# A change to a kernel

A Trainium2 kernel in raw Bass. Each change is traced through the code before it is run; then its result is given, and at the end why.

## The inputs

From the reference program:

~~~python
kernel_name = 'mk_gnn_resnorm_d4_gnn_r16_100e24'
~~~

The reference program's inputs, by name, type and shape:

~~~text
x: float32 [6250, 160]
src: int32 [100000]
dst: int32 [100000]
edge_attr_16: float32 [100000, 16]
edge_attr_3: float32 [100000, 3]
edge_attr_4: float32 [100000, 4]
edge_attr_64: float32 [100000, 64]
edge_attr_8: float32 [100000, 8]
node_vec1: float32 [6250, 1]
L0_gnn_ln1_w0: float32 [64]
L0_gnn_ln1_b0: float32 [64]
L0_gnn_ln1_w1: float32 [32]
L0_gnn_ln2_w0: float32 [64]
L0_gnn_ln2_b0: float32 [64]
L0_gnn_ln2_w1: float32 [32]
L0_gnn_msrc_ws: float32 [64, 64]
L0_gnn_msrc_wv: float32 [32, 32]
L0_gnn_mdst_ws: float32 [64, 64]
L0_gnn_mdst_bs: float32 [64]
L0_gnn_mdst_wv: float32 [32, 32]
L0_gnn_rw1: float32 [64, 64]
L0_gnn_rb1: float32 [64]
L0_gnn_rg1: float32 [64]
L0_gnn_rbe1: float32 [64]
L0_gnn_rw2: float32 [64, 64]
L0_gnn_rb2: float32 [64]
L0_gnn_rg2: float32 [64]
L0_gnn_rbe2: float32 [64]
L0_gnn_rw3: float32 [64, 224]
L0_gnn_roff: float32 [224]
L0_gnn_lin_ws: float32 [96, 128]
L0_gnn_lin_bs: float32 [128]
L0_gnn_lin_wv: float32 [128, 32]
L0_gnn_alpha_dot: float32 [8, 8]
L0_gnn_proj_ws: float32 [64, 64]
L0_gnn_proj_bs: float32 [64]
L0_gnn_proj_wv: float32 [32, 32]
L0_gnn_f1_ws: float32 [64, 192]
L0_gnn_f1_bs: float32 [192]
L0_gnn_f1_wv: float32 [32, 64]
L0_gnn_f2_ws: float32 [128, 64]
L0_gnn_f2_bs: float32 [64]
L0_gnn_f2_wv: float32 [64, 32]
L1_gnn_W_skip0: float32 [64, 96]
L1_gnn_W_skip1: float32 [32, 32]
L1_gnn_W_nl0: float32 [64, 64]
L1_gnn_W_nl1: float32 [32, 32]
L1_gnn_W_fc1: float32 [64, 64]
L1_gnn_W_fc2: float32 [64, 224]
L1_gnn_W_out_s: float32 [96, 96]
L1_gnn_W_out_v: float32 [128, 32]
L2_gnn_gamma_s: float32 [64]
L2_gnn_beta_s: float32 [64]
L2_gnn_gamma_v: float32 [32]
L2_gnn_Ws_src: float32 [64, 64]
L2_gnn_Wv_src: float32 [32, 32]
L2_gnn_Ws_dst: float32 [64, 64]
L2_gnn_Wv_dst: float32 [32, 32]
L2_gnn_W_rbf: float32 [16, 224]
L2_gnn_W_alpha: float32 [96, 64]
L2_gnn_alpha_dot: float32 [1, 4, 16]
L2_gnn_Ws_val: float32 [96, 64]
L2_gnn_Wv_val: float32 [128, 32]
L2_gnn_Wg: float32 [64, 32]
L2_gnn_w2_ss: float32 [64]
L2_gnn_w2_sv: float32 [64]
L2_gnn_w2_vs: float32 [32]
L2_gnn_w2_vv0: float32 [32]
L2_gnn_w2_vv1: float32 [32]
L2_gnn_Ws_vlin: float32 [96, 64]
L2_gnn_Wv_vlin: float32 [128, 32]
L2_gnn_Wps: float32 [64, 64]
L2_gnn_Wpv: float32 [32, 32]
L3_gnn_W_sc_s: float32 [64, 64]
L3_gnn_W_sc_v: float32 [32, 32]
L3_gnn_W1_s: float32 [64, 64]
L3_gnn_W1_v: float32 [32, 32]
L3_gnn_W2_s: float32 [96, 64]
L3_gnn_W2_v: float32 [96, 32]
L3_gnn_W3: float32 [96, 1]
L3_gnn_fcW1: float32 [8, 64]
L3_gnn_fcW2: float32 [64, 192]
~~~

## The kernel

This version passes the check below. Parts that the changes do not touch are left out, as marked.

~~~python
from contextlib import ExitStack
import numpy as np
import concourse.bass as bass
from concourse import mybir
F32 = mybir.dt.float32
I32 = mybir.dt.int32
ALU = mybir.AluOpType
ACT = mybir.ActivationFunctionType
AX = mybir.AxisListType
P = 128
N_NODES, N_EDGES = 6250, 100000
C0, C1 = 64, 32
C1V = 3 * C1
CX = C0 + C1V
G = 4
PAIRS = -(-N_NODES // (P * 2 * G))
NT = PAIRS * 2 * G
ET = 784
NPAD, EPAD = P * NT, P * ET
TM = 4
NM = ET // TM
# ... lines 22 to 26 left out
class Names:
# ... lines 28 to 33 left out
    def sb(self, name, shape, dt=F32):
        return self.ctx.enter_context(self.nc.sbuf_tensor(f"{self.tag}_{name}", shape, dt))
    def ps(self, name, shape):
        return self.ctx.enter_context(self.nc.psum_tensor(f"{self.tag}_{name}", shape, F32))
    def sem(self, name):
        if name not in self.sems:
            self.sems[name] = self.nc.alloc_semaphore(f"{self.tag}_{name}")
        return self.sems[name]
# ... lines 42 to 44 left out
def wait_apart(eng, sem, value, passed):
    if not isinstance(value, int):
        eng.wait_ge(sem, value)
        eng.sem_inc(passed, 1)
    elif value > 0:
        eng.wait_ge(sem, value)
def steps(eng, n_macros, last_skew, body):
# ... lines 52 to 55 left out
        def i_of(skew, more=0):
            i = n - skew
            return (i, i % 2, i // 2) if 0 <= i < n_macros + more else None
        return i_of
    def looped(j, s):
        def i_of(skew, more=0):
            u = (s - skew) % 2
            half = (s - skew - u) // 2
            return (j + half) * 2 + u, u, j + half
# ... lines 65 to 72 left out
def bcast(ap, axis, n):
    ap = ap.unsqueeze(axis)
    shape = list(ap.shape)
    shape[axis] = n
    return ap.to_broadcast(shape)
# ... lines 78 to 81 left out
def setup(nc, ctx, D):
    N = Names(nc, ctx, "w")
    W = {}
    loads = []
    def tile(name, shape, *parts, dt=F32):
        W[name] = N.sb(name, shape, dt)
        loads.extend((W[name], region, src) for region, src in parts)
# ... lines 89 to 91 left out
        r, c = src.shape
        tile(name, shape, *[((slice(a, a + r), slice(b, b + c)), src) for a, b in at])
    W["x"] = N.sb("x", [P, NT, CX])
    W["na"] = N.sb("na", [P, NT])
    W["ident"] = N.sb("ident", [P, P])
# ... lines 97 to 103 stand in the diff
    tile("l0_rw1", [65, 64], ((slice(0, 64), slice(0, 64)), D["L0_gnn_rw1"]), ((slice(64, 65), slice(0, 64)), row(D["L0_gnn_rb1"])))
    tile("l0_rw2", [P, 64], ((slice(64, P), slice(0, 64)), D["L0_gnn_rw2"]))
    blocks("l0_rb2", [1, 64 * TM], row(D["L0_gnn_rb2"]), [(0, 64 * k) for k in range(TM)])
    tile("l0_rw3", [65, 224], ((slice(0, 64), slice(0, 224)), D["L0_gnn_rw3"]), ((slice(64, 65), slice(0, 224)), row(D["L0_gnn_roff"])))
    for k in ("rg1", "rbe1"):
# ... lines 109 to 161 left out
    cleared = [k for k in W if k not in ("x", "na", "ident", "tri", "spare", "half", "norm", "unsorted")]
    with ExitStack() as inner:
        L = Names(nc, inner, "setup")
        filled, loaded, shaped, wiped = L.sem("filled"), L.sem("loaded"), L.sem("shaped"), L.sem("wiped")
        mean = L.sb("mean", [P, 3])
        block = inner.enter_context(nc.Block())
        dst, ends = L.sb("dst", [P, ET], I32), L.sb("ends", [1, 2, P], I32)
        falls, fall_sum, ends_fall = L.sb("falls", [P, ET]), L.sb("fall_sum", [P, 2]), L.sb("ends_fall", [1, P])
        psU = L.ps("psU", [1, 512])
        vec, vec_sq = L.sb("vec", [P, ET, 3]), L.sb("vec_sq", [P, ET, 3])
        @block.gpsimd
        def _(pool):
            nc.gpsimd.memset(W["ident"][:, :], 0.0).then_inc(filled, 1)
            nc.gpsimd.memset(W["tri"][:, :], 1.0).then_inc(filled, 1)
            nc.gpsimd.memset(W["half"][:, :], -0.5).then_inc(filled, 1)
# ... lines 177 to 180 left out
            nc.gpsimd.affine_select(out=W["tri"][:, :], in_=W["tri"][:, :], compare_op=ALU.is_gt, fill=0.0,
                                    base=0, pattern=[[-1, P]], channel_multiplier=1).then_inc(shaped, 1)
        @block.vector
        def _(dve):
            for k in cleared:
# ... lines 186 to 192 stand in the diff
                n += 1
# ... lines 194 to 199 stand in the diff
            dve.sem_inc(L.sem("falls"), 1)
            link(nc.vector.tensor_tensor(ends_fall[:, 0:P - 1], ends[:, 0, 1:P], ends[:, 1, 0:P - 1], ALU.is_lt))
            link(nc.vector.tensor_reduce(ends_fall[:, P - 1:P], ends_fall[:, 0:P - 1], AX.X, ALU.add))
            dve.wait_ge(L.sem("fall_count"), 1)
            link(nc.vector.tensor_tensor(ends_fall[:, 0:1], ends_fall[:, P - 1:P], psU[:, 0:1], ALU.add))
            link(nc.vector.tensor_scalar(W["unsorted"][:, :], ends_fall[:, 0:1], 1.0, None, ALU.min))
# ... lines 206 to 211 stand in the diff
                link(nc.vector.tensor_scalar(m, m, 1.0 / W[k].shape[1], None, ALU.mult))
                link(nc.vector.tensor_scalar(W[k][r, :], W[k][r, :], m, None, ALU.subtract))
            link(nc.vector.tensor_scalar(W["l0_adot"][:, :], W["l0_adot"][:, :], 0.4, None, ALU.mult))
            def scale(k, rows, cols, by):
                t = W[k][rows, cols]
                link(nc.vector.tensor_scalar(t, t, by, None, ALU.mult))
# ... lines 218 to 237 left out
            scale("l3_sc_s", A, A, 1.0 / 8)
            scale("l3_sc_v", A, A, 1.0 / float(np.sqrt(32.0)))
            scale("l3_w2_s", A, slice(0, 64), f)
            scale("l3_w2_s", A, slice(64, 65), 0.1 * f)
            scale("l3_w2_s", slice(64, 96), A, 1.0 / SQ3)
# ... lines 243 to 254 stand in the diff
        @block.tensor
        def _(pe):
            pe.wait_ge(L.sem("falls"), 1)
            nc.tensor.matmul(psU[:, 0:1], fall_sum[:, 0:1], fall_sum[:, 1:2], start=True, stop=True).then_inc(L.sem("fall_count"), 1)
        @block.scalar
        def _(act):
# ... lines 261 to 266 stand in the diff
    wb, wc, wx = vector[0:64, :], vector[64:96, :], vector[96:128, :]
    tile(tag + "_t0", [96, width], *[((slice(0, 96), slice(o, o + s.shape[1])), s) for s, o in scalar])
    tile(tag + "_x0", [128, 96], ((slice(96, 128), slice(0, 32)), wx))
    tile(tag + "_t1", [128, 128], ((slice(0, 32), slice(32, 64)), wx), ((slice(32, 64), slice(64, 96)), wx),
         ((slice(64, 128), slice(96, 128)), wb))
    tile(tag + "_t2", [96, 96], *[((slice(32 * d, 32 * d + 32), slice(32 * d, 32 * d + 32)), wc) for d in range(3)])
def clear(sp, zeros, acc, share, shares, done):
    flat = acc.rearrange("(p t) c -> p (t c)", p=P)
    width = flat.shape[1] // shares
    sp.dma_start(flat[:, bass.ds(share * width, width)], zeros[:, 0:width]).then_inc(done, 16)
    rest = flat.shape[1] - shares * width
    if isinstance(share, int) and share == 0 and rest:
        sp.dma_start(flat[:, shares * width:], zeros[:, 0:rest]).then_inc(done, 16)
F_A, F_D, F_X, F_B, F_C, F_W = 0, 64, 96, 192, 256, 384
def load_directions(nc, S, D, norm):
    vec, dirs = S.sb("vec", [P, ET, 3]), S.sb("dirs", [P, ET, 5])
    loaded, scaled = S.sem("vec_loaded"), S.sem("dirs")
    def sp_part(sp):
        sp.dma_start(vec[:, :, :], D["edge_attr_3"].rearrange("p (t c) -> p t c", c=3)).then_inc(loaded, 16)
    def dve_part(dve):
        dve.wait_ge(loaded, 16)
        nc.vector.tensor_tensor(dirs[:, :, 0:3], vec[:, :, :], bcast(norm[:, :], 2, 3), ALU.mult).then_inc(scaled, 1)
        nc.vector.tensor_tensor(dirs[:, :, 3:5], vec[:, :, 0:2], bcast(norm[:, :], 2, 2), ALU.mult).then_inc(scaled, 1)
# ... lines 290 to 293 left out
def dirs_of(dirs, i, a, b):
    return bcast(dirs[:, bass.ds(i * TM, TM), a:b], 3, C1)
def dve_cross(nc, dve, i, O, tmp, dirs, c0, x0, u0, S, tag):
# ... lines 297 to 300 left out
    tt = nc.vector.tensor_tensor
# ... lines 302 to 306 left out
    C = O[:, :, c0:c0 + C1V]
# ... lines 308 to 312 left out
def pe_linear(nc, pe, i, F, FT, psF, psO, W, w, scalars, ident, S, tag, free_f, free_o, between=None):
    turned, linear, moved = S.sem(tag + "_turned"), S.sem(tag + "_linear"), S.sem(tag + "_FT")
    passed = S.sem("pe_passed")
    c0, x0, u0 = scalars, scalars + C1V, scalars + 2 * C1V
# ... lines 317 to 321 left out
    def maps(k):
# ... lines 323 to 326 left out
        nc.tensor.matmul(o[:, x0:x0 + C1V], f[:, 0:P], W[w + "_x0"][:, :], start=True, stop=False, skip_group_check=True)
        nc.tensor.matmul(o[:, x0:x0 + P], f[:, P:2 * P], W[w + "_t1"][:, :], start=False, stop=True, skip_group_check=True)
        nc.tensor.matmul(o[:, c0:c0 + C1V], f[0:96, 2 * P:3 * P], W[w + "_t2"][:, :], start=True, stop=True,
# ... lines 330 to 340 left out
def act_linear(nc, act, i, FT, psF, O, psO, width, S, tag, between=None):
# ... lines 342 to 359 left out
def sp_indices(sp, i, u, j, ix, D, keys, S, used):
    wait_apart(sp, used[u], j * 16 * TM * len(keys), S.sem("sp_passed"))
    for n, k in enumerate(keys):
        sp.dma_start(ix[u][:, n, :], D[k][:, bass.ds(i * TM, TM)]).then_inc(S.sem(f"ix{u}"), 16)
def pool_gather(nc, pool, i, u, j, ix, tables, into, S, free):
# ... lines 365 to 367 left out
    for t in range(n):
        for k in range(TM):
            pool.indirect_dma_start(into[t][u][:, k, :], None, tables[t], bass.IndirectOffsetOnAxis(ix[u][:, t, k:k + 1], 0))\
# ... lines 371 to 377 left out
def sp_keys(sp, i, u, j, T, D, key, S):
    wait_apart(sp, S.sem("rows"), i - 1, S.sem("sp_passed"))
    sp.dma_start(T["kcol"][u][:, :], D[key][:, bass.ds(i * TM, TM)]).then_inc(S.sem(f"keys{u}"), 16)
    sp.dma_start(T["krow"][u][:, :, :], D[key + "_t"][bass.ds(i * TM, TM), :].partition_broadcast(P))\
# ... lines 382 to 415 left out
def pool_scatter(nc, pool, i, u, j, T, acc, S):
    passed = S.sem("pool_passed")
    wait_apart(pool, S.sem("rows"), i + 1, passed)
    for k in range(TM):
        wait_apart(pool, S.sem("sums"), i * TM + k + 1, passed)
        wait_apart(pool, S.sem(f"added{k}"), i * 16, passed)
        pool.indirect_dma_start(acc[k], bass.IndirectOffsetOnAxis(T["row"][u][:, k:k + 1], 0), T["sums"][u][:, k, :], None,
                                compute_op=ALU.add).then_inc(S.sem(f"added{k}"), 16)
def layer0_edges(nc, W, D, logits):
    LAG = 3
    WEIGHTS, PRODUCT, LINEAR, CROSS, LAST = 2 * LAG, 2 * LAG + 1, 2 * LAG + 2, 2 * LAG + 3, 2 * LAG + 4
    with ExitStack() as ctx:
        S = Names(nc, ctx, "e0")
        sem = S.sem
        dirs, sp_dirs, dve_dirs = load_directions(nc, S, D, W["norm"][0])
# ... lines 431 to 439 left out
        msg, prod, dot = S.sb("msg", [P, TM, CX]), S.sb("prod", [P, TM, C1V]), S.sb("dot", [P, TM, C1])
        F = pair("F", [P, TM, F_W])
        FT, tmp = S.sb("FT", [P, 2, F_W]), S.sb("tmp", [P, 3, TM, C1V])
# ... lines 443 to 449 left out
        def _(sp):
            sp_dirs(sp)
            def body(i_of):
                if m := i_of(0):
                    i, u, j = m
                    wait_apart(sp, sem("pre"), i - 1, sem("sp_passed"))
                    sp.dma_start(es[u][:, :], D["es64"][:, bass.ds(i * ME, ME)]).then_inc(sem(f"es{u}"), 16)
                if m := i_of(WEIGHTS - 1):
                    sp_indices(sp, *m, ix, D, ("src", "dst"), S, [sem("gathered0"), sem("gathered1")])
# ... lines 459 to 463 left out
                if m := i_of(LAST):
                    i, u, j = m
                    wait_apart(sp, sem("cross_done"), i + 1, sem("sp_passed"))
                    sp.dma_start(D["val"][:, bass.ds(i * TM, TM), :], O[u][:, :, 64:224]).then_inc(sem(f"stored{u}"), 16)
# ... lines 468 to 470 left out
            for layer, width in enumerate(ACC_W):
# ... lines 472 to 474 left out
        def _(pool):
            def body(i_of):
                if m := i_of(WEIGHTS):
                    pool_gather(nc, pool, *m, ix, (D["tab_src"], D["tab_dst"]), (gs, gd), S, (sem("msg"), m[0] - 1))
                if c := i_of(1, LAG):
# ... lines 480 to 482 left out
                    nc.gpsimd.tensor_tensor(rstd[u][:, :], var[u][:, :], W["half"][:, 0:2 * TM], ALU.pow).then_inc(sem("rstd"), 1)
            steps(pool, NM, LAST, body)
        @block.scalar
        def _(act):
            def body(i_of):
                if c := i_of(LAG, LAG):
                    j, u, _ = c
                    act.wait_ge(sem("turned_h"), j + 1)
                    wait(act, sem("pre"), min(j + LAG - 1, NM + LAG) if isinstance(j, int) else j + LAG - 1)
# ... lines 492 to 499 left out
                def hidden():
                    if c := i_of(0, LAG):
                        j, u, _ = c
                        act.wait_ge(sem("pre"), j + 1)
# ... lines 504 to 515 left out
        def _(pe):
            passed = sem("pe_passed")
            def body(i_of):
                def hidden():
                    if not (c := i_of(0, LAG)):
                        return
                    j, u, half = c
                    first, second = not isinstance(j, int) or j < NM, not isinstance(j, int) or j >= LAG
                    if first:
                        wait_apart(pe, sem(f"es{u}"), (half + 1) * 16, passed)
# ... lines 526 to 539 left out
                    last.then_inc(sem("pre"), 1)
# ... lines 541 to 565 left out
        def _(dve):
# ... lines 567 to 572 left out
            def body(i_of):
# ... lines 574 to 611 left out
                if m := i_of(LAST):
                    i, u, j = m
                    dve.wait_ge(sem("leaky_a"), 2 * i + 2)
                    dve.sem_inc(sem("dve_passed"), 1)
                    nc.vector.tensor_reduce(logits[:, bass.ds(i * TM, TM), :], xb[:, :, :].rearrange("p t (h a) -> p t h a", a=8),
# ... lines 617 to 622 left out
def dve_products(nc, dve, i, psW, msg, msg0, prod, dot, F, r, S, ready, free, ready0=None):
    tt = nc.vector.tensor_tensor
# ... lines 625 to 632 left out
    tt(F[:, :, F_B:F_B + C0], psW[:, :, 64:128], msg[:, :, 0:C0], ALU.mult)
    tt(comp(F[:, :, F_X:F_X + C1V]), bcast(psW[:, :, 192:224], 2, 3), v, ALU.mult)
    if ready0:
        dve.wait_ge(*ready0)
    tt(F[:, :, F_A:F_A + C0], psW[:, :, 0:64], msg0[:, :, 0:C0], ALU.mult)
    tt(comp(F[:, :, F_C:F_C + C1V]), bcast(psW[:, :, 128:160], 2, 3), v0, ALU.mult)
    dve.wait_ge(S.sem("dot"), i + 1)
    tt(F[:, :, F_D:F_D + C1], psW[:, :, 160:192], dot[:, :, :], ALU.mult).then_inc(S.sem("products"), 1)
def sorted_maxima(nc, W, D, logits, probs, H, tag):
    with ExitStack() as ctx:
        S = Names(nc, ctx, tag)
        dst, gap = S.sb("dst", [P, ET], I32), S.sb("gap", [P, ET + 1])
        ends = S.sb("ends", [H, 2, P], I32)
        link = S.sb("link", [H, P + 1])
# ... lines 647 to 651 left out
        best = S.sb("best", [P, ET, H])
        psC, psR = S.ps("psC", [P, 512]), S.ps("psR", [P, 512])
        sem = S.sem
        block = ctx.enter_context(nc.Block())
        @block.sync
        def _(sp):
            sp.dma_start(dst[:, :], D["dst"]).then_inc(sem("dst"), 16)
            sp.dma_start(ends[:, 0, :], D["dst_t"][0, :].partition_broadcast(H)).then_inc(sem("ends"), 16)
            sp.dma_start(ends[:, 1, :], D["dst_t"][ET - 1, :].partition_broadcast(H)).then_inc(sem("ends"), 16)
# ... lines 661 to 668 left out
        def _(dve):
# ... lines 670 to 677 left out
            dve.wait_ge(sem("dst"), 16)
            dve.wait_ge(sem("ends"), 32)
# ... lines 680 to 701 left out
            for backward in (False, True):
# ... lines 703 to 710 left out
                dve.sem_inc(sem("edge"), 1)
# ... lines 712 to 721 left out
def unsorted_maxima(nc, W, D, logits, probs, H, tag):
    with ExitStack() as ctx:
        S = Names(nc, ctx, tag)
        sem = S.sem
# ... lines 726 to 736 left out
        L = len(stages)
        block = ctx.enter_context(nc.Block())
        def at(eng, name, i):
            eng.wait_ge(step, 1 + i * L + stages.index(name))
        def unsorted(eng):
            return eng.If(eng.value_load(W["unsorted"][0:1, 0:1], min_val=0, max_val=1) == 1)
        def again(eng, i):
            eng.wait_ge(step, 1 + NM * L + i)
        @block.sync
        def _(sp):
            with unsorted(sp):
# ... lines 748 to 751 left out
                sp.sem_inc(step, 1)
                with sp.Fori(0, NM) as i:
                    wait_apart(sp, step, 1 + i * L, sem("sp_passed"))
                    sp.dma_start(kcol[:, :], D["dst"][:, bass.ds(i * TM, TM)]).then_inc(key, 16)
                    sp.dma_start(krow[:, :, :], D["dst_t"][bass.ds(i * TM, TM), :].partition_broadcast(P)).then_inc(key, 16)
                with sp.Fori(0, NM) as i:
                    wait_apart(sp, step, 1 + NM * L + i, sem("sp_passed"))
                    sp.dma_start(kcol[:, :], D["dst"][:, bass.ds(i * TM, TM)]).then_inc(sem("again"), 16)
        @block.tensor
        def _(pe):
            passed = sem("pe_passed")
            with unsorted(pe):
                with pe.Fori(0, NM) as i:
                    wait_apart(pe, step, 1 + i * L + stages.index("turn"), passed)
# ... lines 766 to 768 left out
                    for k in range(TM):
                        wait_apart(pe, step, 1 + i * L + stages.index(f"spread{k}"), passed)
# ... lines 771 to 780 left out
        def _(pool):
            passed = sem("pool_passed")
            with unsorted(pool):
                with pool.Fori(0, NM) as i:
                    wait_apart(pool, key, (i + 1) * 32, passed)
                    wait_apart(pool, step, 1 + i * L + stages.index("same"), passed)
                    for k in range(TM):
                        pool.indirect_dma_start(old[:, k, :], None, D["max"][H][k], bass.IndirectOffsetOnAxis(kcol[:, k:k + 1], 0)).then_inc(got, 16)
                    wait_apart(pool, step, 1 + i * L + stages.index("put"), passed)
                    for k in range(TM):
                        pool.indirect_dma_start(D["max"][H][k], bass.IndirectOffsetOnAxis(row[:, k:k + 1], 0), old[:, k, :], None).then_inc(put, 16)
                    wait_apart(pool, put, (i + 1) * 16 * TM, passed)
                    pool.sem_inc(step, 1)
                with pool.Fori(0, NM) as i:
                    wait_apart(pool, sem("again"), (i + 1) * 16, passed)
                    for n in range(TM):
                        for k in range(TM):
                            pool.indirect_dma_start(found[:, n, k, :], None, D["max"][H][n], bass.IndirectOffsetOnAxis(kcol[:, k:k + 1], 0))\
                                .then_inc(sem("found"), 16)
        @block.vector
        def _(dve):
            tt, ts = nc.vector.tensor_tensor, nc.vector.tensor_scalar
            inner = sem("inner")
            with unsorted(dve):
                nc.vector.tensor_copy(pick[:, :, :], bcast(W["ident"][0:H, 0:H], 2, P)).then_inc(inner, 1)
                nc.vector.memset(low[:, :], NBIG).then_inc(sem("low"), 1)
                with dve.Fori(0, NM) as i:
# ... lines 808 to 814 left out
                    nc.vector.tensor_copy(lt[:, :, :], logits[:, bass.ds(i * TM, TM), :]).then_inc(step, 1)
# ... lines 816 to 818 left out
                    dve.sem_inc(sem("dve_passed"), 1)
# ... lines 820 to 827 left out
                    dve.sem_inc(step, 1)
# ... lines 829 to 837 left out
                with dve.Fori(0, NM) as i:
                    dve.wait_ge(sem("found"), (i + 1) * 16 * TM * TM)
                    tt(found[:, 0:2, :, :], found[:, 0:2, :, :], found[:, 2:4, :, :], ALU.max).then_inc(sem("half"), 1)
                    dve.wait_ge(sem("half"), i + 1)
                    tt(probs[:, bass.ds(i * TM, TM), :], found[:, 0, :, :], found[:, 1, :, :], ALU.max).then_inc(step, 1)
def softmax_weights(nc, W, logits, probs, H, tag):
    with ExitStack() as ctx:
        S = Names(nc, ctx, tag)
        sem = S.sem
        best, power = S.sb("best", [P, ET, H]), S.sb("power", [P, ET, H], I32)
        block = ctx.enter_context(nc.Block())
        chunks = [slice(a, a + ET // 4) for a in range(0, ET, ET // 4)]
        @block.scalar
        def _(act):
            for n, c in enumerate(chunks):
# ... lines 853 to 855 left out
        def _(dve):
# ... lines 857 to 865 left out
            for n_chunk, c in enumerate(chunks):
# ... lines 867 to 874 left out
            for n_chunk, c in enumerate(chunks):
# ... lines 876 to 878 left out
                then(nc.vector.reciprocal(x, x))
                then(nc.vector.scalar_tensor_tensor(out=x, in0=t, scalar=1.0, in1=x, op0=ALU.add, op1=ALU.mult))
                then(tt(x, x, power[:, c, :].bitcast(F32), ALU.mult))
def attention_sums(nc, W, D, probs, layer, H, tag):
# ... lines 883 to 885 left out
    with ExitStack() as ctx:
        S = Names(nc, ctx, tag)
# ... lines 888 to 893 left out
        sem = S.sem
        LAST = 2
        block = ctx.enter_context(nc.Block())
        @block.sync
        def _(sp):
            def body(i_of):
                if m := i_of(0):
                    i, u, j = m
                    wait_apart(sp, sem("weighted"), i - 1, S.sem("sp_passed"))
                    sp.dma_start(val[u][:, :, :], D["val"][:, bass.ds(i * TM, TM), :]).then_inc(sem(f"val{u}"), 16)
                    sp_keys(sp, i, u, j, T, D, "dst", S)
            steps(sp, NM, LAST, body)
        @block.vector
        def _(dve):
            tt = nc.vector.tensor_tensor
            def body(i_of):
                if m := i_of(1):
                    i, u, j = m
                    wait(dve, sem("weighted"), i - 1)
                    nc.vector.tensor_copy(pb[u][:, :, :], probs[:, bass.ds(i * TM, TM), :]).then_inc(sem("pb"), 1)
# ... lines 914 to 946 left out
def convolution_edges(nc, W, D, layer, gather_by, sum_by, tag):
# ... lines 948 to 952 left out
    with ExitStack() as ctx:
        S = Names(nc, ctx, tag)
        if cross:
            dirs, sp_dirs, dve_dirs = load_directions(nc, S, D, W["norm"][1])
            Y = lambda i, a, b: dirs_of(dirs, i, a, b)
        else:
            y = S.sb("y", [P, ET, 4])
            Y = lambda i, a, b: bcast(y[:, bass.ds(i * TM, TM), 1 + a:1 + b], 3, C1)
# ... lines 961 to 966 left out
        prod, dot, bs = S.sb("prod", [P, TM, C1V]), S.sb("dot", [P, TM, C1]), S.sb("bs", [P, TM, C0])
        xw, tmp = S.sb("xw", [P, TM, C1V]), S.sb("tmp", [P, TM, C1V])
# ... lines 969 to 972 left out
        sem = S.sem
        LAST = 3
# ... lines 975 to 977 left out
        def _(sp):
# ... lines 979 to 982 left out
            def body(i_of):
                if m := i_of(0):
                    i, u, j = m
                    wait_apart(sp, sem("pre"), i - 1, S.sem("sp_passed"))
                    sp.dma_start(es[u][:, :], source[0:kin, bass.ds(i * ME, ME)]).then_inc(sem(f"es{u}"), 16)
# ... lines 988 to 1001 left out
        def _(pe):
            passed = sem("pe_passed")
            def body(i_of):
                if m := i_of(0):
# ... lines 1006 to 1008 left out
                    nc.tensor.matmul(psH[:, :], W[f"l{layer}_fc1"][:, :], es[u][:, :], start=True, stop=True).then_inc(sem("pre"), 1)
# ... lines 1010 to 1021 left out
        def _(act):
            if not cross:
                act.wait_ge(sem("y"), 16)
            def body(i_of):
                if m := i_of(0):
                    i, u, j = m
                    act.wait_ge(sem("pre"), i + 1)
# ... lines 1029 to 1035 left out
        def _(dve):
# ... lines 1037 to 1041 left out
            def body(i_of):
                if m := i_of(1):
# ... lines 1044 to 1052 left out
                    else:
                        y0 = y[:, bass.ds(i * TM, TM), 0:1].rearrange("p t c -> p (t c)")
                        tt(g0[:, :, :], g[u][:, :, :], bcast(y0, 2, CX), ALU.mult).then_inc(sem("g0"), 1)
# ... lines 1056 to 1071 left out
                    for half in range(2):
                        c = slice(C1 * half, C1 * half + C1)
# ... lines 1074 to 1086 left out
def layer2_edges(nc, W, D, logits):
    JOIN, PRODUCT, FIRST, CROSS, SECOND_IN, SECOND, CROSS2, LAST = 1, 2, 3, 4, 5, 6, 7, 8
    with ExitStack() as ctx:
        S = Names(nc, ctx, "e2")
        sem = S.sem
        pair = lambda name, shape: [S.sb(f"{name}{u}", shape) for u in range(2)]
        y, dirs = S.sb("y", [P, ET, 4]), S.sb("dirs", [P, ET, 5])
# ... lines 1094 to 1097 left out
        prod, dot, prod2 = S.sb("prod", [P, TM, C1V]), S.sb("dot", [P, TM, C1]), S.sb("prod2", [P, TM, C1V])
        F, F2 = pair("F", [P, TM, F_W]), pair("F2", [P, TM, F_W])
        FT, FT2 = S.sb("FT", [P, 2, F_W]), S.sb("FT2", [P, 2, F_W])
        tmp, tmp2 = S.sb("tmp", [P, 3, TM, C1V]), S.sb("tmp2", [P, 3, TM, C1V])
# ... lines 1102 to 1108 left out
        def _(sp):
            sp.dma_start(y[:, :, :], D["edge_attr_4"].rearrange("p (t c) -> p t c", c=4)).then_inc(sem("y"), 16)
            def body(i_of):
                if m := i_of(0):
                    i, u, j = m
                    sp_indices(sp, i, u, j, ix, D, ("src", "dst"), S, [sem("gathered0"), sem("gathered1")])
                    wait_apart(sp, sem("weights"), i - 1, sem("sp_passed"))
                    sp.dma_start(es[u][:, :], D["es16"][:, bass.ds(i * ME, ME)]).then_inc(sem(f"es{u}"), 16)
                if m := i_of(LAST):
                    i, u, j = m
                    wait_apart(sp, sem("cross2_done"), i + 1, sem("sp_passed"))
                    sp.dma_start(D["val"][:, bass.ds(i * TM, TM), :], O2[u][:, :, 0:CX]).then_inc(sem(f"stored{u}"), 16)
# ... lines 1121 to 1130 left out
        def _(act):
            act.wait_ge(sem("y"), 16)
            def times_y0(to, src, i):
                for k in range(TM):
                    last = nc.scalar.activation(to[:, k, :], src[:, k, :], ACT.Copy, scale=y[:, bass.ds(i * TM + k, 1), 0:1].rearrange("p t c -> p (t c)"))
                return last
            def body(i_of):
                if m := i_of(SECOND_IN):
                    i, u, j = m
# ... lines 1140 to 1146 stand in the diff
                        wait(act, sem("gate_in"), m[0])
                        nc.scalar.activation(valT[:, :], psV[:, :], ACT.Copy).then_inc(sem("valT"), 1)
                def gates():
                    if m := i_of(CROSS):
                        act.wait_ge(sem("gate_in"), m[0] + 1)
                        wait(act, sem("gated"), m[0])
                        nc.scalar.activation(gate[:, :, :], psG[:, 0:P].rearrange("p (t c) -> p t c", t=TM), ACT.Sigmoid).then_inc(sem("gate"), 1)
                if m := i_of(FIRST):
                    i, u, j = m
                    wait(act, sem("gated"), i - 1)
# ... lines 1157 to 1162 left out
                if m := i_of(JOIN):
                    i, u, j = m
                    act.wait_ge(sem("msg"), i + 1)
                    wait(act, sem("products"), i)
                    times_y0(msg0, msg, i).then_inc(sem("msg_y0"), 1)
                if m := i_of(SECOND):
                    i, u, j = m
                    wait(act, sem(f"stored{u}"), j * 16)
# ... lines 1171 to 1176 stand in the diff
            passed = sem("pe_passed")
            GAP = SECOND - FIRST
            def body(i_of):
                def turn_values():
                    if m := i_of(CROSS):
# ... lines 1182 to 1210 left out
                if m := i_of(SECOND):
                    i, u, j = m
                    wait_apart(pe, sem("products2"), i + 1, passed)
                    wait_apart(pe, sem("second_in"), i + 1, passed)
                    ahead = (min(i + GAP + 1, NM) if isinstance(i, int) else i + GAP + 1) * TM
                    after = lambda own, other: (lambda k: (sem(own), i * TM + k - 1) if k > 1 else (sem(other), ahead))
                    pe_linear(nc, pe, i, F2[u], FT2, psF, psO, W, "l2b", 64, W["ident"], S, "lin2",
# ... lines 1218 to 1223 left out
        def _(dve):
            tt = nc.vector.tensor_tensor
            for f in F + F2:
# ... lines 1227 to 1231 left out
            def body(i_of):
# ... lines 1233 to 1238 left out
                if m := i_of(SECOND_IN):
# ... lines 1240 to 1243 left out
                    V2 = comp(F2[u][:, :, F_X:F_X + C1V])
                    tt(V2, comp(O[u][:, :, 128:224]), bcast(gate[:, :, :], 2, 3), ALU.mult).then_inc(sem("gated"), 1)
# ... lines 1246 to 1255 left out
                    a = O[u][:, :, 0:64]
                    nc.vector.scalar_tensor_tensor(out=lk[:, :, :], in0=a, scalar=0.2, in1=a, op0=ALU.mult, op1=ALU.max)\
                        .then_inc(sem("leaky"), 1)
                if m := i_of(SECOND_IN):
                    i, u, j = m
# ... lines 1261 to 1268 stand in the diff
                    dve.wait_ge(sem("leaky"), 2 * i + 1)
                    tt(lk[:, :, :], lk[:, :, :], bcast(W["l2_adot"][:, :], 1, TM), ALU.mult).then_inc(sem("leaky"), 1)
                if m := i_of(SECOND_IN):
                    i, u, j = m
                    dve.wait_ge(sem("prod2"), i + 1)
                    nc.vector.tensor_reduce(F2[u][:, :, F_D:F_D + C1], prod2[:, :, :].rearrange("p t (d c) -> p t c d", d=3), AX.X,
# ... lines 1275 to 1279 left out
                if m := i_of(CROSS):
                    i, u, j = m
                    dve.wait_ge(sem("leaky"), 2 * i + 2)
                    dve.sem_inc(sem("dve_passed"), 1)
                    nc.vector.tensor_reduce(logits[:, bass.ds(i * TM, TM), :], lk[:, :, :].rearrange("p t (h a) -> p t h a", a=16),
                                            AX.X, ALU.add).then_inc(sem("logit"), 1)
            steps(dve, NM, LAST, body)
class Group:
    def __init__(self, S, n, post, pre, n_tab, H):
        self.n = n
        sb = lambda name, shape, dt=F32: S.sb(f"{name}_{n}", shape, dt)
        self.done, self.loaded, self.stored = (S.sem(f"{name}_{n}") for name in ("done", "loaded", "stored"))
# ... lines 1292 to 1298 left out
        if post is not None:
# ... lines 1300 to 1313 left out
            self.turns_i = sb("turns_i", [P, 2, G], I32)
            self.skip = sb("skip", [P, G, CX])
        if pre is not None:
            self.tab = sb("tab", [P, n_tab, G, CX])
        else:
# ... lines 1319 to 1325 stand in the diff
    if post is not None:
        stages += ["pair", "sum"]
        if post in (0, 2):
            stages += ["denom", "recip", "ratio", "share"] if post == 0 else ["denom", "recip", "share"]
        if post == 0:
# ... lines 1331 to 1335 left out
        if post == 0:
            stages += ["residual"]
            stats("ln2_")
            stages += ["turn_n", "move_n", "f1", "attr", "scalars", "gate_t", "gate_v", "gated", "turn_f", "move_f", "f2", "f2_bias",
                       "f2_attr", "both", "whole"]
        if post == 1:
            stages += ["silu", "gate_t", "gate_half", "gated", "whole"]
# ... lines 1343 to 1348 left out
    if pre is not None:
        if pre in (0, 2):
            stats("pre_")
        stages += ["turn_p", "move_p", "tables", "move_t"]
        if pre == 3:
            stages += ["tab_attr"]
    L = len(stages)
    index = {n: k for k, n in enumerate(stages)}
    SECOND = G * P
    n_tab = {0: 2, 2: 2, 1: 1, 3: 1}[pre] if pre is not None else 1
    used = None if post is None else "turn_a" if post in (0, 2) else "move_v"
    H = ACC_W[post] - CX if post in (0, 2) else 1
    HS, HV = C0 // H, C1 // H
    with ExitStack() as ctx:
        S = Names(nc, ctx, f"n{post}{pre}".replace("None", "x"))
        sem = S.sem
        both = [Group(S, n, post, pre, n_tab, H) for n in range(2)]
        X = lambda B, j: W["x"][:, bass.ds((j * 2 + B.n) * G, G), :]
        NA = lambda B, j: W["na"][:, bass.ds((j * 2 + B.n) * G, G)]
        rows = lambda t, g: t.rearrange("(p t) c -> p t c", p=P)[:, bass.ds(g * G, G), :]
        block = ctx.enter_context(nc.Block())
        def at(eng, name, B, j):
            eng.wait_ge(B.done, 1 + j * L + index[name])
        @block.sync
        def _(sp):
            def load(B, j):
                for k in range(TM):
                    sp.dma_start(B.ag[k][:, :, :], rows(D["acc"][post][k][0:NPAD, :], j * 2 + B.n)).then_inc(B.loaded, 16)
            def store(B, j):
                if pre is not None:
                    for n, name in enumerate(("tab_src", "tab_dst")[0:n_tab]):
# ... lines 1380 to 1382 left out
            for B in both:
                sp.sem_inc(B.done, 1)
                sp.sem_inc(B.stored, 16)
            if post is not None:
                for B in both:
                    load(B, 0)
            with sp.Fori(1, PAIRS) as j:
                if post is not None:
                    for B in both:
                        wait_apart(sp, B.done, 1 + (j - 1) * L + index[used], sem("sp_passed"))
                        load(B, j)
                for B in both:
                    wait_apart(sp, B.done, 1 + j * L, sem("sp_passed"))
                    store(B, j - 1)
            for B in both:
                sp.wait_ge(B.done, 1 + PAIRS * L)
                store(B, PAIRS - 1)
            for B in both:
                sp.wait_ge(B.stored, 16 * (1 + PAIRS * n_tab))
        @block.gpsimd
        def _(pool):
            with pool.Fori(0, PAIRS) as j:
                for tag in ("ln2_", "end_", "pre_"):
                    if tag + "root" in index:
                        for B in both:
# ... lines 1408 to 1416 stand in the diff
            def turn(src, a, b, to, base=0):
                for t in range(G):
                    last = nc.tensor.transpose(to[0:b - a, base + P * t:base + P * t + P], src[:, t, a:b], ident[:, :])
                return last
            def times(to, a, *pairs):
                for t in range(G):
                    for n, (f, w) in enumerate(pairs):
# ... lines 1424 to 1426 left out
            def at(eng, name, B, j):
                wait_apart(eng, B.done, 1 + j * L + index[name], sem("pe_passed"))
            pe.wait_ge(sem("ones"), 2)
            with pe.Fori(0, PAIRS) as j:
# ... lines 1431 to 1460 left out
                if post in (1, 3):
# ... lines 1462 to 1476 left out
                    if post == 1:
# ... lines 1478 to 1480 left out
                        for B in both:
                            at(pe, "product_v", B, j)
                            for t in range(G):
                                c = slice(P * t, P * t + P)
                                nc.tensor.matmul(B.wideA[:, t, 0:C1V], B.vT[:, c], W["l1_skip_v"][:, :], start=True, stop=False, skip_group_check=True)
# ... lines 1486 to 1500 left out
                if pre is not None:
                    for B in both:
                        src = B.nrm if pre in (0, 2) else B.out
# ... lines 1504 to 1506 left out
                    for B in both:
                        at(pe, "tables", B, j)
                        times(B.wideB, 0, (B.sT[0:W[f"l{pre}_tab_s"].shape[0], :], W[f"l{pre}_tab_s"][:, :]))
                        times(B.wideA, 0, (B.vT[:, :], W[f"l{pre}_tab_v"][:, :])).then_inc(B.done, 1)
        @block.scalar
        def _(act):
# ... lines 1513 to 1516 left out
            def square(tag, source, j):
                for B in both:
                    src = source(B)
                    at(act, tag + "square", B, j)
                    nc.scalar.activation(B.sqr[:, :, 0:C0], B.cen[:, :, 0:C0], ACT.Square)
                    nc.scalar.activation(B.sqr[:, :, C0:CX], src[:, :, C0:CX], ACT.Square).then_inc(B.done, 1)
            with act.Fori(0, PAIRS) as j:
# ... lines 1524 to 1528 left out
                if post == 0:
                    square("ln2_", lambda B: B.res, j)
# ... lines 1531 to 1579 left out
                if post is not None:
# ... lines 1581 to 1583 left out
                if pre in (0, 2):
                    square("pre_", lambda B: B.out, j)
                if pre is not None:
                    for B in both:
                        at(act, "move_p", B, j)
                        if pre == 0:
                            move(B.sT, B.psA, 64, W["l0_ln1_w0"][:, 0:1], W["l0_ln1_b0"][:, 0:1])
                            last = move(B.vT, B.second, 96, W["l0_ln1_w1"][:, 0:1])
                        elif pre == 2:
# ... lines 1593 to 1598 left out
                    for B in both:
                        at(act, "move_t", B, j)
                        act.wait_ge(B.stored, 16 + j * 16 * n_tab)
                        for n in range(n_tab):
                            nc.scalar.activation(B.tab[:, n, :, 0:C0], B.wideB[:, :, C0 * n:C0 * n + C0], ACT.Copy)
                            last = nc.scalar.activation(B.tab[:, n, :, C0:CX], B.wideA[:, :, C1V * n:C1V * n + C1V], ACT.Copy)
                        last.then_inc(B.done, 1)
        @block.vector
        def _(dve):
# ... lines 1608 to 1612 left out
            def stats_eq(tag, source, j, dv, eps):
# ... lines 1614 to 1631 left out
                for B in both:
                    at(dve, tag + "norm", B, j)
                    tt(B.nrm[:, :, 0:C0], B.cen[:, :, 0:C0], bcast(B.st[:, 0, :], 2, C0), ALU.mult)
                    tt(B.nrm[:, :, C0:CX], vectors(B), bcast(B.st[:, 1, :], 2, C1V), ALU.mult).then_inc(B.done, 1)
            for B in both:
                nc.vector.memset(B.sT[64:65, :], 1.0).then_inc(sem("ones"), 1)
            with dve.Fori(0, PAIRS) as j:
                if post is not None:
                    for B in both:
                        at(dve, "pair", B, j)
                        dve.wait_ge(B.loaded, (j + 1) * 16 * TM)
# ... lines 1643 to 1648 left out
                if post in (0, 2):
# ... lines 1650 to 1653 left out
                    for B in both:
                        at(dve, "recip", B, j)
                        nc.vector.reciprocal(B.den[:, :, :], B.den[:, :, :]).then_inc(B.done, 1)
# ... lines 1657 to 1660 left out
                    for B in both:
                        at(dve, "share", B, j)
# ... lines 1663 to 1674 left out
                if post == 0:
# ... lines 1676 to 1678 left out
                    stats_eq("ln2_", lambda B: B.res, j, C1V, 1e-5)
# ... lines 1680 to 1683 left out
                    for B in both:
                        at(dve, "gated", B, j)
# ... lines 1686 to 1702 left out
                if post == 1:
# ... lines 1704 to 1706 left out
                    for B in both:
                        at(dve, "gated", B, j)
                        tt(comp(B.out[:, :, C0:CX]), comp(B.wideA[:, :, 0:C1V]), bcast(B.th[:, :, :], 2, 3), ALU.mult).then_inc(B.done, 1)
# ... lines 1710 to 1719 left out
                if post == 3:
# ... lines 1721 to 1736 left out
                    for B in both:
# ... lines 1738 to 1741 left out
                        for n, c in enumerate((c1, c2, c3)):
# ... lines 1743 to 1753 left out
                    for B in both:
# ... lines 1755 to 1764 left out
                        dve.sem_inc(B.done, 1)
# ... lines 1766 to 1768 left out
                    for B in both:
                        at(dve, "conv_attr", B, j)
                        tt(B.out[:, :, 0:C0], B.wideB[:, :, 0:C0], bcast(B.whole_t[:, 0, :], 2, C0), ALU.mult)
                        tt(B.out[:, :, C0:CX], B.wideB[:, :, 65:161], bcast(B.whole_t[:, 0, :], 2, C1V), ALU.mult).then_inc(B.done, 1)
# ... lines 1773 to 1781 left out
                    for B in both:
                        at(dve, "whole", B, j)
                        dve.sem_inc(B.done, 1)
                if post is not None:
# ... lines 1786 to 1801 left out
                    for B in both:
                        at(dve, "end_norm", B, j)
                        if pre is None:
# ... lines 1805 to 1809 left out
                if pre in (0, 2):
                    if post is None:
# ... lines 1812 to 1815 left out
                    stats_eq("pre_", lambda B: B.out, j, C1V if pre == 0 else C1, 1e-5)
                if pre == 3:
# ... lines 1818 to 1820 left out
def graph_network(nc, D):
    with ExitStack() as ctx:
        W = setup(nc, ctx, D)
        node_phase(nc, W, D, None, 0)
        for layer, H, edges in ((0, 8, layer0_edges), (2, 4, layer2_edges)):
            with ExitStack() as inner:
                logits = inner.enter_context(nc.sbuf_tensor(f"logits{layer}", [P, ET, H], F32))
                edges(nc, W, D, logits)
# ... lines 1829 to 1870 left out
    D = {}
    for k, a in arrays.items():
        D[k] = nc.dram_tensor("in_" + k, a.shape, mybir.dt.from_np(a.dtype), kind="ExternalInput").ap()
    for k in ("tab_src", "tab_dst"):
        D[k] = nc.dram_tensor(k, (NPAD, CX), F32, kind="Internal").ap()
# ... lines 1876 to 1884 left out
~~~

## The check

Each version is built for the chip and then run in the instruction-level simulator with its race detector on. The run must end, and the outputs must be finite and agree with the reference within bounds. A version can fail by a data race, a semaphore race, a deadlock, NaN or inf, wrong values, a read of memory that it has not written, or a refusal by the build. The simulator fills memory that was never written with NaN and refuses most reads of bytes that still belong to an earlier tile.

## Change 1, to the kernel above

~~~diff
--- before.py
+++ after.py
@@ -97,7 +97,7 @@
     W["tri"] = N.sb("tri", [P, P])
     W["spare"] = N.sb("spare", [P, 1], I32)
     W["zeros"] = N.sb("zeros", [P, 512])
-    W["half"] = N.sb("half", [P, ET // PAIRS])
+    W["half"] = N.sb("half", [P, 16])
     W["unsorted"] = N.sb("unsorted", [1, 1], I32)
     W["norm"] = [N.sb(f"norm{n}", [P, ET]) for n in range(2)]
     diag3 = [(C1 * d, C1 * d) for d in range(3)]
@@ -186,7 +186,6 @@
                 t = W[k]
                 last = nc.vector.memset(t[:, :], 0.0)
             last.then_inc(wiped, 1)
-            dve.wait_ge(loaded, 16 * (len(loads) + 6))
             n = 0
             def link(ins):
                 nonlocal n
@@ -194,6 +193,7 @@
                 ins.then_inc(shaped_dve, 1)
                 dve.wait_ge(shaped_dve, n)
             shaped_dve = L.sem("shaped_dve")
+            dve.wait_ge(L.sem("edges"), 16 * 4)
             link(nc.vector.tensor_tensor(falls[:, 0:ET - 1], dst[:, 1:ET], dst[:, 0:ET - 1], ALU.is_lt))
             link(nc.vector.tensor_reduce(fall_sum[:, 0:1], falls[:, 0:ET - 1], AX.X, ALU.add))
             link(nc.vector.memset(fall_sum[:, 1:2], 1.0))
@@ -206,6 +206,16 @@
             link(nc.vector.tensor_tensor(vec_sq[:, :, :], vec[:, :, :], vec[:, :, :], ALU.mult))
             link(nc.vector.tensor_reduce(W["norm"][1][:, :], vec_sq[:, :, :], AX.X, ALU.add))
             link(nc.vector.tensor_scalar(W["norm"][0][:, :], W["norm"][1][:, :], 1e-12, None, ALU.add))
+            for k in range(2):
+                x, y, z = W["norm"][k], falls[:, :], vec_sq[:, :, 0]
+                dve.sem_inc(L.sem("square"), 1)
+                dve.wait_ge(L.sem("root"), k + 1)
+                link(nc.vector.reciprocal(y, y))
+                link(nc.vector.tensor_tensor(z, y, y, ALU.mult))
+                link(nc.vector.tensor_tensor(z, z, x[:, :], ALU.mult))
+                link(nc.vector.tensor_scalar(z, z, -0.5, 1.5, ALU.mult, ALU.add))
+                link(nc.vector.tensor_tensor(x[:, :], y, z, ALU.mult))
+            dve.wait_ge(loaded, 16 * (len(loads) + 2))
             for c, (k, r) in enumerate((("l0_rw1", slice(0, 65)), ("l0_rw2", slice(64, P)), ("l0_rb2", slice(0, 1)))):
                 m = mean[r, c:c + 1]
                 link(nc.vector.tensor_reduce(m, W[k][r, :], AX.X, ALU.add))
@@ -243,12 +253,12 @@
             scale("l3_w2_v", A, A, f)
         @block.sync
         def _(sp):
+            sp.dma_start(dst[:, :], D["dst"]).then_inc(L.sem("edges"), 16)
+            for n, t in enumerate((0, ET - 1)):
+                sp.dma_start(ends[:, n, :], D["dst_t"][t:t + 1, :]).then_inc(L.sem("edges"), 16)
+            sp.dma_start(vec[:, :, :], D["edge_attr_3"].rearrange("p (t c) -> p t c", c=3)).then_inc(L.sem("edges"), 16)
             sp.dma_start(W["x"][:, :, :], D["x"].rearrange("(p t) c -> p t c", p=P)).then_inc(loaded, 16)
             sp.dma_start(W["na"][:, :], D["node_vec1"]).then_inc(loaded, 16)
-            sp.dma_start(dst[:, :], D["dst"]).then_inc(loaded, 16)
-            for n, t in enumerate((0, ET - 1)):
-                sp.dma_start(ends[:, n, :], D["dst_t"][t:t + 1, :]).then_inc(loaded, 16)
-            sp.dma_start(vec[:, :, :], D["edge_attr_3"].rearrange("p (t c) -> p t c", c=3)).then_inc(loaded, 16)
             sp.wait_ge(wiped, 1)
             for t, region, src in loads[0::2]:
                 sp.dma_start(t[region], src).then_inc(loaded, 16)
@@ -261,6 +271,9 @@
             act.wait_ge(wiped, 1)
             for t, region, src in loads[1::2]:
                 act.dma_start(t[region], src).then_inc(loaded, 16)
+            for n in range(2):
+                act.wait_ge(L.sem("square"), n + 1)
+                nc.scalar.activation(falls[:, :], W["norm"][n][:, :], ACT.Sqrt).then_inc(L.sem("root"), 1)
     return W
 def message_weights(tile, tag, scalar, vector):
     width = max(o + s.shape[1] for s, o in scalar)
@@ -1140,7 +1153,7 @@
                     wait(act, sem("lin2_turned"), (i - 1) * TM)
                     nc.scalar.activation(F2[u][:, :, F_B:F_B + C0], O[u][:, :, 64:128], ACT.Sigmoid).then_inc(sem("sig"), 1)
                     act.wait_ge(sem("sig"), i + 1)
-                    times_y0(F2[u][:, :, F_A:F_A + C0], F2[u][:, :, F_B:F_B + C0], i).then_inc(sem("second_in"), 1)
+                    times_y0(F2[u][:, :, F_A:F_A + C0], F2[u][:, :, F_B:F_B + C0], i)
                 def raw_values():
                     if m := i_of(CROSS):
                         act.wait_ge(sem("val_T"), m[0] + 1)
@@ -1171,6 +1184,11 @@
                     act_linear(nc, act, i, FT2, psF, O2[u], psO, O2_W, S, "lin2", gates)
                 else:
                     gates()
+                if m := i_of(SECOND_IN):
+                    i, u, j = m
+                    act.wait_ge(sem("gated"), i + 1)
+                    act.sem_inc(sem("act_passed"), 1)
+                    times_y0(F2[u][:, :, F_C:F_C + C1V], F2[u][:, :, F_X:F_X + C1V], i).then_inc(sem("second_in"), 1)
             steps(act, NM, LAST, body)
         @block.tensor
         def _(pe):
@@ -1261,8 +1279,6 @@
                     dve.wait_ge(sem("gated"), i + 1)
                     wait(dve, sem("products2"), i)
                     tt(comp(prod2[:, :, :]), comp(F2[u][:, :, F_X:F_X + C1V]), dirs_of(dirs, i, 0, 3), ALU.mult).then_inc(sem("prod2"), 1)
-                    y0 = y[:, bass.ds(i * TM, TM), 0:1].rearrange("p t c -> p (t c)")
-                    tt(F2[u][:, :, F_C:F_C + C1V], F2[u][:, :, F_X:F_X + C1V], bcast(y0, 2, C1V), ALU.mult)
                 if m := i_of(CROSS):
                     i, u, j = m
                     dve_cross(nc, dve, i, O[u], tmp, dirs, 128, 224, 320, S, "cross")
@@ -1319,7 +1335,6 @@
             self.final = sb("final", [P, G, CX])
 def node_phase(nc, W, D, post, pre):
     PI = float(np.pi)
-    norms = W["norm"][(pre or 0)] if pre in (0, 1) else None
     stages = []
     def stats(tag):
         stages.extend(tag + n for n in ("mean", "scale_mean", "centre", "square", "sum", "var", "root", "norm"))
@@ -1408,9 +1423,6 @@
                             at(pool, tag + "root", B, j)
                             nc.gpsimd.tensor_tensor(B.st[:, :, :], B.st[:, :, :], W["half"][:, 0:2 * G].rearrange("p (a t) -> p a t", a=2), ALU.pow)\
                                 .then_inc(B.done, 1)
-                if norms is not None:
-                    share = norms[:, bass.ds(j * (ET // PAIRS), ET // PAIRS)]
-                    nc.gpsimd.tensor_tensor(share, share, W["half"][:, 0:ET // PAIRS], ALU.pow).then_inc(sem("norms"), 1)
         @block.tensor
         def _(pe):
             ident = W["ident"]
~~~

### Trace

1. The hunks in order.
   - `W["half"]` shrinks from `[P, ET // PAIRS]` to `[P, 16]`.
   - The `loaded` wait leaves the head of the setup DVE stream, and a wait on the new semaphore `edges` for 64 enters.
   - DVE gains a two-trip loop over `norm[k]`, `falls`, `vec_sq[:, :, 0]`, `square` and `root`, then a wait on `loaded` for `16 * (len(loads) + 2)`.
   - SP issues dst, two ends rows and vec first, on `edges`.
   - ACT gains two Sqrt activations.
   - In `layer2_edges`, ACT's F_A product loses its `second_in` increment, an ACT product into F_C carries it at the end of the body, and the DVE product into F_C goes.
   - `node_phase` loses `norms` and the Pool pow.

2. Is `half` still wide enough? PAIRS = ceil(6250/1024) = 7, so the old width was 784 // 7 = 112. The printed readers take `0:2 * TM` = 0:8 and `0:2 * G` = 0:8. The one 112-wide reader is the removed Pool pow. The memset covers all 16 columns. This closes, and SBUF use falls.

3. Do the semaphore counts agree? The old six extra DMAs were x, na, dst, two ends and vec. Now `edges` gets dst 16, ends 32, vec 16 = 64, matching `16 * 4`. `loaded` gets x, na and the loads, matching `len(loads) + 2`. Each wait needs the full total of its semaphore, so no partial completion of another DMA can satisfy it. The Trainium skill's DMA page says only the full count means that all data landed; both waits use it.

4. Does anything between the `edges` wait and the later `loaded` wait read a loaded weight? Those lines use dst, falls, fall_sum, ends, ends_fall, psU, `unsorted`, vec, vec_sq and the norms. All DMA-written inputs among them are on `edges`. The first weight read, `W[k][r, :]` in the mean loop, comes after the `loaded` wait. `cleared` excludes norm and unsorted, and the memsets of weights still precede `wiped`, which SP and ACT await before loading. Closed.

5. The handshake, k = 0. `link` on the write of `norm[0]` waits for its completion; all earlier reads of `falls` are linked too. `square` becomes 1. ACT waits for 1, reads `norm[0]`, writes all 784 columns of `falls`, and raises `root` to 1. DVE waits for 1 and inverts `falls`. The last `link` confirms completion of `norm[0] = y * z`, so reads of `falls` are over. For k = 1, `square` becomes 2, ACT overwrites `falls`, `root` becomes 2. Could ACT start the second activation early? It needs `square` at 2, issued only after that link. Column 783 of `falls`, unwritten by the comparison, is written by ACT before it is read. Every chained DVE step has a semaphore wait, which the Trainium skill's Vector page names as one cure for a stale same-engine read-after-write. Closed.

6. Can setup deadlock? ACT waits `wiped`, issues its DMAs, then waits `square`. DVE gives `wiped` before everything, then needs `edges` (SP, issued without a wait) and `fall_count` from PE, which needs `falls`. DVE needs ACT's Sqrt before `loaded`, but ACT's load DMAs are already issued by then, and nothing on ACT waits for `loaded`. No cycle.

7. Are the numbers right? y = 1/sqrt(x); z = y·y, then z·x, then 1.5 − 0.5z; result y·z. That is one Newton step for x^(−1/2). The skill's ScalarE page gives Sqrt up to 58 ULP measured on [1,2), and the step squares such an error away. `norm[0]` has 1e-12 added, so its root is about 1e-6 at least. Could `norm[1]` be 0 in the 352 padding edges? Then 1/0 is inf and inf·inf·0 is NaN. The old pow gave inf at the same point and `dirs = vec * norm` would give 0·inf = NaN there, so a zero-length vector gives the same `dirs`. The padding value is on lines left out; for a zero-length vector nothing newly nonfinite follows in `dirs`.

8. Does the removal of the Pool pow leave a raw norm? The old pow ran over 7 × 112 = 784 columns for pre 0 (`norm[0]`) and pre 1 (`norm[1]`). Both are now complete at setup's end, before their readers in `load_directions`. No printed line waits on `norms`.

9. In layer 2, who writes F_C before PE reads it? Body at step n: ACT's late block has i = n − 5. It waits `gated` for i + 1, incremented by DVE's write of V2, which is F_X of `F2[u]`. Then four activations multiply by y0 per k, the last raising `second_in` to i + 1. PE reads at SECOND, in step n + 1 for that i, after `wait_apart(pe, sem("second_in"), i + 1, passed)`. F_A went earlier down ACT's strict FIFO, so the later increment covers it as well. For i = 0: step 5 makes `second_in` 1, step 6 uses it. For i = 195: step 200 gives 196, step 201 uses it. A middle trip, i = 100: step 105 gives 101.

10. Can the new `gated` wait block? At step n, `gates()` has m[0] = n − 4 and already waits `gated` for n − 4, which is i + 1. The added wait asks for the same count, later in the same ACT stream. At the drain, where CROSS is absent, DVE's gated write of i = n − 5 needs the gate sigmoid of the previous step and PE turns already complete. The order on ACT puts act_linear of i = n − 6 before it, which needs `second_in` n − 5, given in the previous body. No cycle is visible; other DVE waits before the gated write are on lines left out.

11. Is F_C overwritten while PE still turns trip i − 2? ACT waited `lin2_turned` for (i − 1) · TM earlier in the same body: for i = 2, 4 turns, which is all of trip 0. And F_X: ACT now reads it, so DVE's rewrite for i must follow that read of i − 2. DVE had to wait for PE's turns of i − 2 before overwriting F_X (its exact line is left out); those turns follow `second_in` i − 1, which follows the ACT read. The order is transitive. DVE's reads of F_X for prod2 run beside ACT's read, which is read against read.

12. Are operands legal? Scale is `[P, 1]` fp32 from SBUF, y is awaited at the ACT head, and F_X and F_C have 96 columns each, 192:288 and 256:352. Do they overlap? F_X is F_X:F_X + 96 with `F_A, F_D, F_X, F_B, F_C` = 0, 64, 96, 192, 256, so F_X is 96:192 and F_C is 256:352. The start 192 above was F_B's, so the ranges are disjoint. The value equals the old DVE product. `act_passed` is only raised. Setup adds three semaphores, layer 2 perhaps one, against two `norms` gone; the total is not printed.

13. Weighing: the riskiest new access is ACT's read of F_X and write of F_C, closed by `act.wait_ge(sem("gated"), i + 1)` and by the `second_in` increment moved onto the last activation. Residual doubt lies in left-out waits on `second_in` or `norms`. The forecast is a pass.

Verdict before the run: it passes the check (chance of passing: 87 in 100).

### Result

The version passed the check.

## Why change 1 passed

A near version failed with a data race:

~~~text
RaceCondition: Single-core race (core 0)
READ(setup_falls) without proper synchronization with prior op WRITE(setup_falls) which is DVE instruction #77, but this READ is only synchronized with DVE instructions through #76.
Prior Instruction I-154 : DVE Reciprocal wait:S[setup_root]>=1 out=[dt.float32@setup_falls_set:[[784, 128], [1, 784]]] in=[dt.float32@setup_falls_set:[[784, 128], [1, 784]]]  update:S[setup_shaped_dve]++1
[cut]
~~~

From that version to this one:

~~~diff
--- before.py
+++ after.py
@@ -207,8 +207,8 @@
             link(nc.vector.tensor_reduce(W["norm"][1][:, :], vec_sq[:, :, :], AX.X, ALU.add))
             link(nc.vector.tensor_scalar(W["norm"][0][:, :], W["norm"][1][:, :], 1e-12, None, ALU.add))
-            for n in range(2):
-                x, y, z = W["norm"][n], falls[:, :], vec_sq[:, :, 0]
+            for k in range(2):
+                x, y, z = W["norm"][k], falls[:, :], vec_sq[:, :, 0]
                 dve.sem_inc(L.sem("square"), 1)
-                dve.wait_ge(L.sem("root"), n + 1)
+                dve.wait_ge(L.sem("root"), k + 1)
                 link(nc.vector.reciprocal(y, y))
                 link(nc.vector.tensor_tensor(z, y, y, ALU.mult))
@@ -1188,4 +1188,5 @@
                     i, u, j = m
                     act.wait_ge(sem("gated"), i + 1)
+                    act.sem_inc(sem("act_passed"), 1)
                     times_y0(F2[u][:, :, F_C:F_C + C1V], F2[u][:, :, F_X:F_X + C1V], i).then_inc(sem("second_in"), 1)
             steps(act, NM, LAST, body)
~~~

The fragile place is the new `norm` loop in the setup DVE function. `link` declares `nonlocal n`, adds 1, increments `shaped_dve` and waits for `n`. That wait orders each DVE operation after the previous one only while `n` equals the number of increments issued. The loop is in the same function, so its variable must not be `n`; `for k in range(2):` leaves the counter alone.

The near version wrote `for n in range(2):`. On its first trip `n` became 0, so `link(nc.vector.reciprocal(y, y))` waited for `shaped_dve` at 1, a value passed long before. The next line, `link(nc.vector.tensor_tensor(z, y, y, ALU.mult))`, reads `falls` with no wait for that reciprocal. The message gives I-154, the reciprocal, as DVE #77 and the read as synchronised only through #76. The reader is likely this multiply, as the message does not name it.

The deciding rule is the counter in the code. The Vector skill page adds that DRAIN does not make a same-engine read-after-write safe. In layer 2, `act.wait_ge(sem("gated"), i + 1)` and `second_in` on the last activation order the moved F_C product. The pass settles nothing about the chip.

The trace in hindsight. The forecast was right. Step 5 decided setup, but its "Every chained DVE step has a semaphore wait" took each wait as effective; the trace never asked whether the new loop leaves `link`'s `n` intact, the point on which the near version failed. Step 12 has one false number, "192:288" for F_X; the same step corrects it to 96:192, with F_C at 256:352. The other counts hold: 7 pairs, 64 on `edges`, 196 trips, `second_in` 101 at i = 100. Steps 7, 10 and 11 rested partly on left-out lines: the padding value, waits before the gated write, and the wait guarding F_X. The pass settles for the simulator that no deadlock, race or nonfinite value arises there on the run made.

To carry over. When a loop is added to a function where a helper keeps a `nonlocal` semaphore count, check that the loop variable does not rebind that count; a wait for a value already passed before an operation's own increment does not order that operation.
